# A change to a kernel

A Trainium2 kernel in raw Bass for eight cores. Each change is traced through the code before it is run; then its result is given, and at the end why.

## The inputs

From the reference program:

~~~python
kernel_name = 'mk_recurrent_d1_jaxref_1024_50e3e6'
def setup_inputs(seed: int = 0):
    np.random.seed(seed)
    _w = jnp.asarray
    def _L0_attn_setup():
        import jax, jax.numpy as jnp
        import numpy as np
        N_HEADS = 8
        HEAD_DIM = 128
        D_MODEL = N_HEADS * HEAD_DIM
        B, T = (4, 4096)
        FORGET_LB = 0.9
        RMS_EPS = 1e-06
        def _rmsnorm(x, w):
            var = jnp.mean(x * x, axis=-1, keepdims=True)
            return x * jax.lax.rsqrt(var + RMS_EPS) * w
        key = jax.random.key(seed)
        ks = jax.random.split(key, 4)
        x = jax.random.normal(ks[0], (B, T, D_MODEL), dtype=jnp.float32)
        norm_w = jnp.ones((D_MODEL,), dtype=jnp.float32)
        w_forget = jax.random.normal(ks[1], (D_MODEL, D_MODEL), dtype=jnp.float32) * 0.02
        w_input = jax.random.normal(ks[2], (D_MODEL, D_MODEL), dtype=jnp.float32) * 0.02
        w_output = jax.random.normal(ks[3], (D_MODEL, D_MODEL), dtype=jnp.float32) * 0.02
        return {'x': x, 'norm_w': norm_w, 'w_forget': w_forget, 'w_input': w_input, 'w_output': w_output}
    _L0_attn_in = _L0_attn_setup()
    def _L0_ffn_setup():
        import jax, jax.numpy as jnp
        import numpy as np
        H = 1024
        I = 4096
        E = 4
        LN_EPS = 1e-12
        def _layer_norm(x, gamma, beta, eps=LN_EPS):
            mu = jnp.mean(x, axis=-1, keepdims=True)
            var = jnp.mean(jnp.square(x - mu), axis=-1, keepdims=True)
            return (x - mu) * jax.lax.rsqrt(var + eps) * gamma + beta
        key = jax.random.key(seed)
        ks = jax.random.split(key, 8)
        B, S = (4, 512)
        scale = 0.02
        return {'hidden_states': jax.random.normal(ks[0], (B, S, H), jnp.float32), 'W_router': jax.random.normal(ks[1], (H, E), jnp.float32) * scale, 'W1': jax.random.normal(ks[2], (E, H, I), jnp.float32) * scale, 'b1': jax.random.normal(ks[3], (E, I), jnp.float32) * scale, 'Wo': jax.random.normal(ks[4], (I, H), jnp.float32) * scale, 'bo': jax.random.normal(ks[5], (H,), jnp.float32) * scale, 'ln_gamma': jnp.ones((H,), jnp.float32), 'ln_beta': jnp.zeros((H,), jnp.float32)}
    _L0_ffn_in = _L0_ffn_setup()
    _d = {
        "L0_attn_x": _L0_attn_in["x"],
        "L0_attn_norm_w": _L0_attn_in["norm_w"],
        "L0_attn_w_forget": _L0_attn_in["w_forget"],
        "L0_attn_w_input": _L0_attn_in["w_input"],
        "L0_attn_w_output": _L0_attn_in["w_output"],
        "L0_ffn_W_router": _L0_ffn_in["W_router"],
        "L0_ffn_W1": _L0_ffn_in["W1"],
        "L0_ffn_b1": _L0_ffn_in["b1"],
        "L0_ffn_Wo": _L0_ffn_in["Wo"],
        "L0_ffn_bo": _L0_ffn_in["bo"],
        "L0_ffn_ln_gamma": _L0_ffn_in["ln_gamma"],
        "L0_ffn_ln_beta": _L0_ffn_in["ln_beta"],
    }
    _x0 = _d["L0_attn_x"]
    _d["L0_attn_x"] = jax.random.normal(jax.random.fold_in(jax.random.key(seed), 1), (16, 2048, 1024), dtype=_x0.dtype)
    del _x0
    return _d
~~~

## The kernel

This version passes the check below. Parts that the changes do not touch are left out, as marked.

~~~python
import contextlib
import numpy as np
import concourse.bass as bass
import concourse.mybir as mybir
from concourse.bass_utils import run_bass_kernel_spmd
F32 = mybir.dt.float32
BF16 = mybir.dt.bfloat16
I32 = mybir.dt.int32
AF = mybir.ActivationFunctionType
OP = mybir.AluOpType
AX = mybir.AxisListType
D = 1024
KC = 8
T = 4096
TT = 512
NT = 8
SUB = 4
NB = 32
I_FF = 4096
IC = 32
E = 4
SL = 8
CH = 4
SW = 384
NSLOT = (T + E * (SW - 1)) // SW
SB = SW // 128
NBK = SB * NSLOT
NR = 3
ROW = T + SW
ES = CH * 128
# ... lines 31 to 33 left out
FORGET_LB = 0.9
ROUND = 12582912.0
XG = 12
KB = 1024
OFF_C, OFF_W1, OFF_XT, OFF_ST, OFF_LO = 17 * KB, 31 * KB, 95 * KB, 179 * KB, 206 * KB
W1BANKS = [0, 1, 2, 7, 3, 4]
FC = 3
NWB = len(W1BANKS)
BEGIN = ["T0", "R0", "C", "F", "W", "V0", "O"]
SUMS_FROM = {2: 3, 3: 11, 4: 16, 5: 23, 6: 28, 7: 35}
PE_AT = {q: [] for q in range(NT * KC)}
SUMS_AT = {1: [(1, 0), (1, 1)], 2: [(1, 2), (1, 3)]}
STAT_AT, ROOT_AT, XR_AT, XN_AT = {2: 1}, {3: 1}, {3: [(1, 0)], 4: [(1, 1)]}, {6: (1, 0), 7: (1, 1)}
PE_AT[5] += [("T", 1, 0), ("T", 1, 1)]
PE_AT[6] += [("T", 1, 2), ("T", 1, 3), ("T", 1, 4)]
PE_AT[7] += [("T", 1, 5), ("T", 1, 6), ("T", 1, 7)]
PE_AT[9].append(("R", 1))
for _t, _q in SUMS_FROM.items():
    for _i in range(4):
        SUMS_AT.setdefault(_q + _i, []).append((_t, _i))
        PE_AT[_q + 7 + _i] += [("T", _t, 2 * _i), ("T", _t, 2 * _i + 1)]
    STAT_AT[_q + 3], ROOT_AT[_q + 4] = _t, _t
# ... lines 56 to 59 left out
    PE_AT[8 * _t - 1].append(("V", _t))
PE_AT[50].append(("S", 1))
PE_AT[57].append(("S", 2))
PE_AT[62].append(("S", 3))
SORT_AT = {48: 1, 51: 2, 52: 3, 53: 4, 54: 5, 55: 6, 58: 7, 59: 8, 63: 9}
def counts():
    tr, vl = {}, {}
    for step in BEGIN:
        if step[0] == "T":
            for k in range(KC):
                tr["T", int(step[1]), k] = len(tr)
        elif step[0] in "RV":
            vl[step[0], int(step[1])] = len(vl)
    for q in range(NT * KC):
        if q >= KC:
            tr["Y", q // KC - 1, q % KC] = len(tr)
        for what in PE_AT[q]:
            if what[0] == "T":
                tr[what] = len(tr)
            else:
                vl[what] = len(vl)
    for b in range(NBK):
        if b == 2 * SB:
            for i in range(KC):
                tr["Y", NT - 1, i] = len(tr)
        for i in range(2):
            tr["G", b, i] = len(tr)
    return tr, vl
def build_core():
    nc = bass.Bass("TRN2", target_bir_lowering=False)
    xin = nc.dram_tensor("x", [T, D], F32, kind="ExternalInput").ap()
    wf = nc.dram_tensor("wf", [D, D], F32, kind="ExternalInput").ap()
    wiw = nc.dram_tensor("wiw", [D, D], F32, kind="ExternalInput").ap()
    wow = nc.dram_tensor("wow", [D, D], F32, kind="ExternalInput").ap()
    norw = nc.dram_tensor("norw", [D], F32, kind="ExternalInput").ap()
    wr = nc.dram_tensor("wr", [D, E], F32, kind="ExternalInput").ap()
    w1 = nc.dram_tensor("w1", [E, D, I_FF], F32, kind="ExternalInput").ap()
    b1 = nc.dram_tensor("b1", [E, I_FF], F32, kind="ExternalInput").ap()
    wo = nc.dram_tensor("wo", [I_FF, D], F32, kind="ExternalInput").ap()
    bo = nc.dram_tensor("bo", [D], F32, kind="ExternalInput").ap()
    gam = nc.dram_tensor("gam", [D], F32, kind="ExternalInput").ap()
    bet = nc.dram_tensor("bet", [D], F32, kind="ExternalInput").ap()
    out = nc.dram_tensor("out", [T, D], F32, kind="ExternalOutput").ap()
    xnr = nc.dram_tensor("xnr", [T, D], BF16, kind="Internal").ap()
    ysr = nc.dram_tensor("ysr", [T, D], BF16, kind="Internal").ap()
    inter = nc.dram_tensor("inter", [NT, 128, IC, TT], BF16, kind="Internal").ap()
    at_ = {"c": OFF_C}
    def place(name, shape, dt, off):
        return nc.alloc_sbuf_tensor_at(name, shape, dt, offset=off)
    def cst(name, shape, dt):
        size = int(np.prod(shape[1:])) * (2 if dt == BF16 else 4)
        off = at_["c"]
        at_["c"] = off + (size + 31) // 32 * 32
        assert at_["c"] <= OFF_W1
        return place(name, shape, dt, off)
# ... lines 115 to 126 left out
    norw_cm = cst("norw_cm", [128, KC], F32)
# ... lines 128 to 148 left out
    wfT = place("wfT", [128, KC * D], BF16, OFF_XT)
    woT = place("woT", [128, KC * D], BF16, OFF_XT + 16 * KB)
    xrT = [place("xrT%d" % i, [128, KC * TT], BF16, OFF_XT + 32 * KB + 8 * KB * i) for i in range(4)]
    wi_nat = place("wi_nat", [128, KC * D], BF16, OFF_XT + 48 * KB)
    r_slot = place("r_slot", [128, NB * 2 * NBK], BF16, OFF_XT + 64 * KB)
    r_unit = place("r_unit", [128, NB * 2 * NB], BF16, OFF_XT + 70 * KB)
    f_sb = [place("f_sb%d" % i, [128, TT], F32, OFF_ST + 2 * KB * i) for i in range(4)]
    o_sb = [place("o_sb%d" % i, [128, TT], F32, OFF_ST + 8 * KB + 2 * KB * i) for i in range(4)]
    u_sb = [place("u_sb%d" % i, [128, TT], F32, OFF_ST + 16 * KB + 2 * KB * i) for i in range(2)]
    s_sb = [place("s_sb%d" % i, [128, TT], F32, OFF_ST + 20 * KB + 2 * KB * i) for i in range(2)]
    wow_nat = place("wow_nat", [128, KC * D], BF16, OFF_ST)
    ytm = [place("ytm%d" % h, [128, SUB * TT], BF16, OFF_XT + 74 * KB + 4 * KB * h) for h in range(2)]
    hidx = place("hidx", [128, KC * 128], F32, OFF_ST + 16 * KB)
    wf_nat = place("wf_nat", [128, KC * D], BF16, OFF_LO)
    work = place("work", [128, 512], F32, OFF_ST + 24 * KB)
    bias_step = place("bias_step", [128, NSLOT * IC], F32, OFF_XT + 82 * KB)
    yfm = [place("yfm0", [128, KC * TT], BF16, OFF_LO), place("yfm1", [128, KC * TT], BF16, OFF_LO + 8 * KB)]
# ... lines 166 to 183 left out
    with es:
        bank = [es.enter_context(nc.psum_tensor("bank%d" % i, [128, TT], F32)) for i in range(8)]
        pj = bank[0:3]
        vb = bank[3:5]
        tr = [bank[5].bitcast(BF16), bank[6].bitcast(BF16)]
        wt = [bank[i].bitcast(BF16) for i in range(3)]
        vl = bank[7]
        def sem(name):
            return es.enter_context(nc.semaphore(name))
        d_x = [sem("d_x0"), sem("d_x1")]
        d_wr, d_wi = sem("d_wr"), sem("d_wi")
        d_wf, d_wo = [sem("d_wf0"), sem("d_wf1")], [sem("d_wo0"), sem("d_wo1")]
# ... lines 196 to 205 left out
        v_cst, v_norm, v_y, v_wv = sem("v_cst"), sem("v_norm"), sem("v_y"), sem("v_wv")
# ... lines 207 to 210 left out
        a_acc, a_root, a_g, a_rms = sem("a_acc"), sem("a_root"), sem("a_g"), sem("a_rms")
        tr_R, tr_F = [sem("tr_R0"), sem("tr_R1")], [sem("tr_F0"), sem("tr_F1")]
        vl_R, vl_F = sem("vl_R"), sem("vl_F")
        pj_R, pj_F = [sem("pj_R%d" % i) for i in range(3)], [sem("pj_F%d" % i) for i in range(3)]
        vb_R, vb_F = [sem("vb_R0"), sem("vb_R1")], [sem("vb_F0"), sem("vb_F1")]
        cs_R, wv_R = sem("cs_R"), sem("wv_R")
        wt_R, wt_F = [sem("wt_R%d" % i) for i in range(3)], [sem("wt_F%d" % i) for i in range(3)]
        w_R, w_F = [sem("w_R%d" % i) for i in range(NWB)], [sem("w_F%d" % i) for i in range(NWB)]
        u_R = sem("u_R")
        TR, VL = counts()
        def nth(n, of):
            return n // of + 1
        def g_of(s, ch, j):
            if s == 0 and ch < FC:
                return FC * j + ch
            return (s * CH + ch) * NSLOT + j
        NG1 = SL * CH * NSLOT
        def stored(r, rows):
            return 16 * len(range(r, rows, NR))
        with nc.Block() as block:
            @block.sync
            def _(sy):
                def load_x(t):
                    if t >= 2:
                        sy.wait_ge(v_norm, t - 1)
                    sy.dma_start(
                        out=x_buf[t % 2][:, :].rearrange("p (s d) -> p s d", s=SUB),
                        in_=xin[t * TT:(t + 1) * TT, :].rearrange("(s p) d -> p s d", p=128),
                    ).then_inc(d_x[t % 2], 16)
                def store_xn(t):
                    sy.wait_ge(v_norm, t + 1)
                    sy.dma_start(
                        out=xnr[t * TT:(t + 1) * TT, :].rearrange("(s p) d -> p s d", p=128),
                        in_=xn[:, :].rearrange("p (s d) -> p s d", s=SUB),
                    ).then_inc(d_xn, 16)
                def store_y(t, h):
                    for i in (4 * h + 2, 4 * h + 3):
                        n = TR["Y", t, i]
                        sy.wait_ge(tr_F[n % 2], nth(n, 2))
                    sy.dma_start(
                        out=ysr[t * TT:(t + 1) * TT, h * TT:(h + 1) * TT].rearrange("(s p) d -> p s d", p=128),
                        in_=ytm[h][:, :].rearrange("p (s d) -> p s d", s=SUB),
                    ).then_inc(d_y[h], 16)
                load_x(0)
                sy.dma_start(out=b1nat[:, :], in_=b1[:, :].rearrange("e (c p) -> (e c) p", p=128)).then_inc(d_cst, 16)
                sy.dma_start(out=nornat[:, :], in_=norw[:].rearrange("(k p) -> k p", p=128)).then_inc(d_cst, 16)
                store_xn(0)
                sy.wait_ge(d_wo[0], 16)
                load_x(1)
                sy.wait_ge(d_wo[1], 16)
                load_x(2)
                for q in range(NT * KC):
                    if q in XN_AT and XN_AT[q][1] == 1:
                        t = XN_AT[q][0]
                        store_xn(t)
                        if t + 2 < NT:
# ... lines 267 to 274 left out
                for c in range(IC):
                    last = g_of(c // CH, c % CH, NSLOT - 1)
                    sy.wait_ge(w_F[last % NWB], nth(last, NWB))
                    sy.dma_start(
                        out=inter[:, :, c, :].rearrange("t p n -> p t n"),
# ... lines 280 to 297 left out
                for t in range(1, NT):
                    for h in range(2):
                        if t >= 2:
                            sy.wait_ge(u_R, 4 * (t - 1))
                        sy.dma_start(out=it[t % 2][h][:, :], in_=inter[t, :, 16 * h:16 * h + 16, :]).then_inc(d_it[t % 2][h], 16)
                sy.wait_ge(d_out[0], 16 * (NB // 2))
                sy.wait_ge(d_out[1], 16 * (NB // 2))
            @block.gpsimd
            def _(g):
# ... lines 307 to 313 left out
                g.drain().then_inc(g_prep, 1)
                g.dma_start(out=wr_bf[:, :].rearrange("p (k e) -> p k e", k=KC),
                            in_=wr[:, :].rearrange("(k p) e -> p k e", p=128)).then_inc(d_wr, 16)
                for h in range(2):
                    g.dma_start(out=wf_nat[:, h * 4 * D:(h + 1) * 4 * D].rearrange("p (j k) -> p j k", j=4),
                                in_=wf[h * TT:(h + 1) * TT, :].rearrange("(j p) k -> p j k", p=128)).then_inc(d_wf[h], 16)
                g.dma_start(out=wi_nat[:, :].rearrange("p (j k) -> p j k", j=KC),
                            in_=wiw[:, :].rearrange("(j p) k -> p j k", p=128)).then_inc(d_wi, 16)
                for h in range(2):
                    g.dma_start(out=wow_nat[:, h * 4 * D:(h + 1) * 4 * D].rearrange("p (j k) -> p j k", j=4),
                                in_=wow[h * TT:(h + 1) * TT, :].rearrange("(j p) k -> p j k", p=128)).then_inc(d_wo[h], 16)
                def fmax(n):
                    gf = 2 * n
                    g.wait_ge(pj_F[gf % 3], nth(gf, 3))
                    g.tensor_scalar(f_sb[n % 4][:, :], f_sb[n % 4][:, :], 2.0, FORGET_LB, OP.min, OP.max).then_inc(g_fmax, 1)
                def gather(b):
                    if b == 0:
                        g.wait_ge(v_idx, 1)
                        g.wait_ge(d_xn, 16 * NT)
                    if b >= XG:
                        last = TR["G", b - XG, 1]
                        g.wait_ge(tr_R[last % 2], nth(last, 2))
                    g.indirect_dma_start(
                        out=xg[b % XG][:, :], out_offset=None, in_=xnr[:, :],
                        in_offset=bass.IndirectOffsetOnAxis(ap=idx_s[:, b:b + 1], axis=0),
                    ).then_inc(d_g[b % XG], 16)
                def load_rows(s, k):
                    g.dma_start(
                        out=w1k[s % 2][k][:, :].rearrange("p (e i) -> p e i", e=E),
                        in_=w1[:, k * 128:(k + 1) * 128, s * ES:(s + 1) * ES].rearrange("e p i -> p e i"),
                    ).then_inc(d_w1[s % 2], 16)
                def load_w1(s):
                    for k in range(KC):
                        load_rows(s, k)
# ... lines 348 to 393 left out
                def scatter(n):
                    g.wait_ge(v_o, n + 1)
                    g.indirect_dma_start(out=out[:, :], out_offset=bass.IndirectOffsetOnAxis(ap=idx_u[:, n:n + 1], axis=0),
                                         in_=zv[n % 2][:, :], in_offset=None).then_inc(d_out[n % 2], 16)
                for h in range(2):
                    g.wait_ge(d_y[h], 16 * NT)
                for n in range(3):
                    gather_unit(n)
# ... lines 402 to 413 left out
                g.wait_ge(d_out[1], 16 * (NB // 2))
            @block.tensor
            def _(te):
                def fill_tr(n):
                    if n >= 2:
                        te.wait_ge(tr_F[n % 2], n // 2)
                def emptied_tr(last):
                    te.wait_ge(tr_F[last % 2], nth(last, 2))
                    te.wait_ge(tr_F[(last - 1) % 2], nth(last - 1, 2))
                def fill_vl(step):
                    if VL[step] >= 1:
                        te.wait_ge(vl_F, VL[step])
                def do_T(t, k):
                    n = TR["T", t, k]
                    te.wait_ge(v_xr, t + 1)
                    fill_tr(n)
                    for sub in range(SUB):
                        ins = te.transpose(tr[n % 2][:, sub * 128:(sub + 1) * 128],
                                           xr[t % 2][:, sub * D + k * 128:sub * D + (k + 1) * 128], ident_bf[:, :])
                    ins.then_inc(tr_R[n % 2], 1)
                def do_R(t):
                    emptied_tr(TR["T", t, KC - 1])
                    if t == 0:
                        te.wait_ge(d_wr, 16)
                    fill_vl(("R", t))
                    for sub in range(SUB):
                        for k in range(KC):
                            ins = te.matmul(vl[:, sub * E:(sub + 1) * E],
                                            xrT[t % 4][:, k * TT + sub * 128:k * TT + (sub + 1) * 128],
                                            wr_bf[:, k * E:(k + 1) * E], start=(k == 0), stop=(k == KC - 1))
                    ins.then_inc(vl_R, 1)
                def do_wT(step, nat, landed):
                    for h in range(2):
                        te.wait_ge(landed[h], 16)
                        for k in range(KC):
                            n = (16 if step == "O" else 0) + KC * h + k
                            if n >= 3:
                                te.wait_ge(wt_F[n % 3], n // 3)
                            for i in range(4):
                                j = 4 * h + i
                                ins = te.transpose(wt[n % 3][:, i * 128:(i + 1) * 128],
                                                   nat[:, j * D + k * 128:j * D + (k + 1) * 128], ident_bf[:, :])
                            ins.then_inc(wt_R[n % 3], 1)
                def do_C():
                    te.wait_ge(d_cst, 32)
                    te.transpose(vb[0][:, 0:128], b1nat[:, :], ident_f[:, :])
                    te.transpose(vb[0][:, 128:128 + KC], nornat[:, :], ident_f[0:KC, 0:KC]).then_inc(cs_R, 1)
                def do_W():
                    te.wait_ge(d_wi, 16)
                    for k in range(KC):
                        for h in range(KC):
                            ins = te.matmul(vb[1][:, k * KC + h:k * KC + h + 1],
                                            wi_nat[:, h * D + k * 128:h * D + (k + 1) * 128], ones_bf[:, 0:1],
                                            start=True, stop=True)
                    ins.then_inc(wv_R, 1)
                def do_V(t):
                    fill_vl(("V", t))
                    if t == 0:
                        te.wait_ge(v_wv, 1)
                    else:
                        emptied_tr(TR["T", t, KC - 1])
                    for k in range(KC):
                        ins = te.matmul(vl[:, :], wvp[:, k * 128:(k + 1) * 128], xrT[t % 4][:, k * TT:(k + 1) * TT],
                                        start=(k == 0), stop=(k == KC - 1))
                    ins.then_inc(vl_R, 1)
                def do_Y(t, i):
                    h, sub = i // 4, i % 4
                    te.wait_ge(v_y, KC * t + 4 * (h + 1))
                    n = TR["Y", t, i]
                    fill_tr(n)
                    for j in range(4):
                        c = 4 * h + j
                        ins = te.transpose(tr[n % 2][:, j * 128:(j + 1) * 128],
                                           yfm[t % 2][:, c * TT + sub * 128:c * TT + (sub + 1) * 128], ident_bf[:, :])
                    ins.then_inc(tr_R[n % 2], 1)
                def do_S(i):
                    fill_vl(("S", i))
# ... lines 491 to 494 left out
                    else:
                        te.wait_ge(v_pos, i - 1)
                        of, nh = (r_slot, NBK) if i == 2 else (r_unit, NB)
                        for b in range(NB):
                            ins = te.matmul(vl[:, 0:2 * nh], oh_lo[:, b * 128:(b + 1) * 128],
                                            of[:, b * 2 * nh:(b + 1) * 2 * nh], start=(b == 0), stop=(b == NB - 1))
                    ins.then_inc(vl_R, 1)
                def do_chunk(q):
                    t, c = q // KC, q % KC
                    for which, wT in ((0, wfT), (1, woT)):
                        g_ = 2 * q + which
                        if g_ >= 3:
                            te.wait_ge(pj_F[g_ % 3], g_ // 3)
                        for k in range(KC):
                            ins = te.matmul(pj[g_ % 3][:, :], wT[:, k * D + c * 128:k * D + (c + 1) * 128],
                                            xrT[t % 4][:, k * TT:(k + 1) * TT], start=(k == 0), stop=(k == KC - 1))
                        ins.then_inc(pj_R[g_ % 3], 1)
                    if c == 0:
                        te.wait_ge(vl_F, VL["V", t] + 1)
                    if q >= 2:
                        te.wait_ge(vb_F[q % 2], q // 2)
                    te.matmul(vb[q % 2][:, :], sel_bf[:, c * 128:(c + 1) * 128], vs_bf[t % 2][:, :],
                              start=True, stop=True).then_inc(vb_R[q % 2], 1)
                    if t > 0:
                        do_Y(t - 1, c)
                    for what in PE_AT[q]:
                        if what[0] == "T":
                            do_T(what[1], what[2])
                        elif what[0] == "R":
                            do_R(what[1])
                        elif what[0] == "V":
                            do_V(what[1])
                        else:
                            do_S(what[1])
                te.wait_ge(v_cst, 1)
                for k in range(KC):
                    do_T(0, k)
                do_R(0)
                do_C()
                do_wT("F", wf_nat, d_wf)
                do_W()
                do_V(0)
                do_wT("O", wow_nat, d_wo)
                for n in range(29, 32):
                    te.wait_ge(wt_F[n % 3], nth(n, 3))
                er = []
                for q in range(NT * KC):
                    do_chunk(q)
                    if q >= 57:
                        for j in range(2 * (q - 57), 2 * (q - 57) + 2):
                            r = te.alloc_register("expert%d" % j)
                            te.reg_load(r, eoff_i[0:1, j:j + 1])
                            er.append(r)
                def do_G(j, h):
                    b = SB * j + h
                    te.wait_ge(d_g[b % XG], 16 * (b // XG + 1))
                    for kq in range(2):
                        n = TR["G", b, kq]
                        fill_tr(n)
                        for q in range(4):
                            k = 4 * kq + q
                            ins = te.transpose(tr[n % 2][:, q * 128:(q + 1) * 128],
                                               xg[b % XG][:, k * 128:(k + 1) * 128], ident_bf[:, :])
                        ins.then_inc(tr_R[n % 2], 1)
                for i in range(3):
                    last = 2 * KC * NT - 1 - i
                    te.wait_ge(pj_F[last % 3], nth(last, 3))
                te.wait_ge(vl_F, len(VL))
                def first(s, ch, j):
                    n = g_of(s, ch, j)
                    if n >= NWB:
                        te.wait_ge(w_F[n % NWB], n // NWB)
                    elif n >= 4:
                        te.wait_ge(vb_F[n - 4], NT * KC // 2)
                    v = bass.RuntimeValue.of_register_unchecked(
                        er[j], min_val=0, max_val=3 * ES, guaranteed_mod_val=0, out_of_modulus=1 << s)
                    held = []
                    if ch > 0:
                        v = v + ch * 128
                        held.append(te.to_reg(v))
                    held.append(te.to_reg(v * 2))
                    for k in range(KC):
                        ins = te.matmul(bank[W1BANKS[n % NWB]][:, 0:SW], w1k[s % 2][k][:, bass.ds(v, 128)],
                                        xT[:, (j * KC + k) * SW:(j * KC + k + 1) * SW],
                                        start=(k == 0), stop=(k == KC - 1))
                        te.free_register(bass.RegisterHandle(name=ins.ins.ins[1].regref, engine=te.engine))
                    ins.then_inc(w_R[n % NWB], 1)
                    for r in held:
                        te.free_register(r)
# ... lines 584 to 605 left out
                def second(u, c, half, b):
                    return te.matmul(bank[2 * (u % 4) + half][:, :],
                                     it[b][c // 16][:, (c % 16) * TT + (u % 4) * 128:(c % 16) * TT + (u % 4) * 128 + 128],
                                     wo_sb[c // 16][:, (c % 16) * D + half * TT:(c % 16) * D + (half + 1) * TT],
                                     start=(c == 0), stop=(c == IC - 1))
# ... lines 611 to 649 left out
            def _(sc):
# ... lines 651 to 664 left out
                def root(t):
                    sc.wait_ge(v_var, t + 1)
                    sc.activation(stt[t % 2][:, 20:28], stt[t % 2][:, 20:28], AF.Sqrt).then_inc(a_root, 1)
                def ev_T(t, k):
                    n = TR["T", t, k]
                    sc.wait_ge(tr_R[n % 2], nth(n, 2))
                    sc.copy(xrT[t % 4][:, k * TT:(k + 1) * TT], tr[n % 2][:, 0:TT]).then_inc(tr_F[n % 2], 1)
                def ev_wT(step, dst):
                    for i in range(1, 16, 2):
                        n = i + (16 if step == "O" else 0)
                        h, k = i // KC, i % KC
                        sc.wait_ge(wt_R[n % 3], nth(n, 3))
                        sc.activation(dst[:, k * D + h * TT:k * D + (h + 1) * TT], wt[n % 3][:, 0:TT], AF.Identity,
                                      scale=norw_cm[:, k:k + 1]).then_inc(wt_F[n % 3], 1)
                def ev_R(t):
                    sc.wait_ge(vl_R, VL["R", t] + 1)
                    sc.copy(lg_all[:, t * SUB * E:(t + 1) * SUB * E], vl[:, 0:SUB * E]).then_inc(vl_F, 1)
                def ev_V(t):
                    sc.wait_ge(vl_R, VL["V", t] + 1)
                    sc.copy(vs_bf[t % 2][:, :], vl[:, :]).then_inc(vl_F, 1)
                def ev_Y(t, i):
                    h, sub = i // 4, i % 4
                    if t > 0 and sub == 0:
                        sc.wait_ge(d_y[h], 16 * t)
                    n = TR["Y", t, i]
                    sc.wait_ge(tr_R[n % 2], nth(n, 2))
                    sc.copy(ytm[h][:, sub * TT:(sub + 1) * TT], tr[n % 2][:, 0:TT]).then_inc(tr_F[n % 2], 1)
                def do_chunk(q):
                    for which, dst in ((0, f_sb), (1, o_sb)):
                        g_ = 2 * q + which
                        sc.wait_ge(pj_R[g_ % 3], nth(g_, 3))
                        if q >= 4 and which == 0:
                            sc.wait_ge(v_y, q - 3)
                        sc.activation(dst[q % 4][:, :], pj[g_ % 3][:, :], AF.Sigmoid).then_inc(pj_F[g_ % 3], 1)
                    if q >= KC:
                        ev_Y(q // KC - 1, q % KC)
                    for what in PE_AT[q]:
                        if what[0] == "T":
                            ev_T(what[1], what[2])
                        elif what[0] == "R":
                            ev_R(what[1])
                        elif what[0] == "V":
                            ev_V(what[1])
                    for tile_part in SUMS_AT.get(q, []):
                        sums(*tile_part)
                    if q in ROOT_AT:
                        root(ROOT_AT[q])
                for part in range(4):
                    sums(0, part)
                root(0)
                for k in range(KC):
                    ev_T(0, k)
                ev_R(0)
                sc.wait_ge(v_cm, 1)
                ev_wT("F", wfT)
                ev_V(0)
                ev_wT("O", woT)
                for q in range(NT * KC):
                    do_chunk(q)
                def ev_G(j, h, half):
                    n = TR["G", SB * j + h, half]
                    if j == 12 and h == 0:
                        for i in range(2):
                            sc.wait_ge(d_y[i], 16 * NT)
                    sc.wait_ge(tr_R[n % 2], nth(n, 2))
                    sc.copy(xT[:, j * KC * SW:(j + 1) * KC * SW].rearrange("p (k n) -> p k n", k=KC)
                            [:, 4 * half:4 * half + 4, h * 128:(h + 1) * 128],
                            tr[n % 2][:, 0:TT].rearrange("p (k n) -> p k n", k=4)).then_inc(tr_F[n % 2], 1)
                for h in range(SB):
                    for half in range(2):
# ... lines 735 to 754 left out
            def _(v):
                def stat(t):
                    q = stt[t % 2]
                    v.wait_ge(a_acc, t + 1)
                    v.tensor_scalar(q[:, 8:12], q[:, 0:4], 1.0 / D, None, OP.mult)
                    v.drain()
                    v.scalar_tensor_tensor(q[:, 12:16], q[:, 8:12], -1.0, q[:, 8:12], OP.mult, OP.mult)
                    v.drain()
                    v.scalar_tensor_tensor(q[:, 16:20], q[:, 4:8], 1.0 / D, q[:, 12:16], OP.mult, OP.add)
                    v.drain()
                    v.tensor_scalar(q[:, 20:24], q[:, 16:20], EPS1, None, OP.add)
                    v.tensor_scalar(q[:, 24:28], q[:, 16:20], 1.0 + EPS2, EPS1 * EPS2, OP.mult, OP.add)
                    v.drain().then_inc(v_var, 1)
                def make_xr(t, half):
                    q = stt[t % 2]
                    if half == 0:
                        v.wait_ge(a_root, t + 1)
                        v.reciprocal(q[:, 20:28], q[:, 20:28])
                        v.drain()
                        if t >= 2:
                            for k in (KC - 2, KC - 1):
                                last = TR["T", t - 2, k]
                                v.wait_ge(tr_R[last % 2], nth(last, 2))
                    for sub in (2 * half, 2 * half + 1):
                        v.tensor_scalar(xr[t % 2][:, sub * D:(sub + 1) * D], x_buf[t % 2][:, sub * D:(sub + 1) * D],
                                        q[:, 8 + sub:9 + sub], q[:, 24 + sub:25 + sub], OP.subtract, OP.mult)
                    if half == 1:
                        v.drain().then_inc(v_xr, 1)
                def make_xn(t, half):
                    q = stt[t % 2]
                    if t >= 1 and half == 0:
                        v.wait_ge(d_xn, 16 * t)
                    for sub in (2 * half, 2 * half + 1):
                        v.tensor_scalar(xn[:, sub * D:(sub + 1) * D], x_buf[t % 2][:, sub * D:(sub + 1) * D],
                                        q[:, 8 + sub:9 + sub], q[:, 20 + sub:21 + sub], OP.subtract, OP.mult)
                    if half == 1:
                        v.drain().then_inc(v_norm, 1)
                def ev_wT(step, dst):
                    for i in range(0, 16, 2):
                        n = i + (16 if step == "O" else 0)
                        h, k = i // KC, i % KC
                        v.wait_ge(wt_R[n % 3], nth(n, 3))
                        v.tensor_scalar(dst[:, k * D + h * TT:k * D + (h + 1) * TT], wt[n % 3][:, 0:TT],
                                        norw_cm[:, k:k + 1], None, OP.mult).then_inc(wt_F[n % 3], 1)
                def do_chunk(n):
                    t, c = n // KC, n % KC
                    go = 2 * n + 1
                    v.wait_ge(vb_R[n % 2], nth(n, 2))
                    v.wait_ge(g_fmax, n + 1)
                    v.scalar_tensor_tensor(u_sb[n % 2][:, :], f_sb[n % 4][:, :], 1.0, vb[n % 2][:, :],
                                           OP.subtract, OP.mult).then_inc(vb_F[n % 2], 1)
                    v.drain()
                    v.tensor_tensor_scan(s_sb[n % 2][:, :], f_sb[n % 4][:, :], u_sb[n % 2][:, :],
                                         0.0 if t % 4 == 0 else carry[:, c:c + 1], OP.mult, OP.add)
                    v.drain()
                    v.wait_ge(pj_F[go % 3], nth(go, 3))
                    if t >= 2 and c == 0:
                        for i in (KC - 2, KC - 1):
                            last = TR["Y", t - 2, i]
                            v.wait_ge(tr_R[last % 2], nth(last, 2))
                    v.tensor_copy(carry[:, c:c + 1], s_sb[n % 2][:, TT - 1:TT])
                    v.tensor_tensor(yfm[t % 2][:, c * TT:(c + 1) * TT], o_sb[n % 4][:, :], s_sb[n % 2][:, :],
                                    OP.mult).then_inc(v_y, 1)
                    if n in STAT_AT:
                        stat(STAT_AT[n])
                    for tile_half in XR_AT.get(n, []):
                        make_xr(*tile_half)
                    if n in XN_AT:
                        make_xn(*XN_AT[n])
                    if n in SORT_AT:
                        sort_part[SORT_AT[n]]()
# ... lines 826 to 930 left out
                def places():
                    v.tensor_tensor(oh_lo[:, :].rearrange("p (b m) -> p b m", b=NB),
                                    iota_bf[:, :].rearrange("p (o m) -> p o m", o=1).broadcast_to([128, NB, 128]),
                                    lo_bf.rearrange("p (b o) -> p b o", o=1).broadcast_to([128, NB, 128]), OP.is_equal)
                    v.drain()
# ... lines 936 to 946 left out
                def ids(dst, nh):
                    v.tensor_copy(pre[:, 0:nh], vl[:, nh:2 * nh])
                    v.drain()
                    v.scalar_tensor_tensor(dst, vl[:, 0:nh], 128.0, pre[:, 0:nh], OP.mult, OP.add)
                    v.drain().then_inc(vl_F, 1)
                def sort5():
                    digits(spos)
                    places()
                def sort6():
                    blocks(r_slot, NBK)
                def sort7():
                    v.wait_ge(vl_R, VL["S", 2] + 1)
                    ids(idx_s[:, :], NBK)
                    v.drain().then_inc(v_idx, 1)
                    digits(pos)
                    places()
                def sort8():
                    blocks(r_unit, NB)
# ... lines 965 to 986 left out
                v.tensor_scalar(tri_bf[:, :], iota_f[:, :], pidx[:, :], None, OP.is_gt)
                v.tensor_scalar(sel_bf[:, :], hidx[:, :], pidx[:, :], -1.0, OP.is_equal, OP.mult)
                v.drain().then_inc(v_cst, 1)
                stat(0)
                for half in range(2):
                    make_xr(0, half)
                for half in range(2):
                    make_xn(0, half)
                v.wait_ge(cs_R, 1)
                v.tensor_copy(b1cm[:, :], vb[0][:, 0:128])
                v.tensor_copy(norw_cm[:, :], vb[0][:, 128:128 + KC])
                v.drain().then_inc(v_cm, 1)
                ev_wT("F", wfT)
                v.wait_ge(wv_R, 1)
                v.tensor_tensor(wvp[:, :].rearrange("p (k m) -> p k m", k=KC)[:, :, 0:KC],
                                vb[1][:, 0:KC * KC].rearrange("p (k h) -> p k h", k=KC),
                                norw_cm[:, :].rearrange("p (k o) -> p k o", o=1).broadcast_to([128, KC, KC]), OP.mult)
                v.drain().then_inc(v_wv, 1)
                ev_wT("O", woT)
                for n in range(NT * KC):
                    do_chunk(n)
                for b in range(SB, NBK):
                    n, j, h = TR["G", b, 0], b // SB, b % SB
                    if b == 12 * SB:
                        for i in range(2):
                            v.wait_ge(d_y[i], 16 * NT)
                    v.wait_ge(tr_R[n % 2], nth(n, 2))
                    v.tensor_copy(xT[:, j * KC * SW:(j + 1) * KC * SW].rearrange("p (k n) -> p k n", k=KC)
                                  [:, 0:4, h * 128:(h + 1) * 128],
                                  tr[n % 2][:, 0:TT].rearrange("p (k n) -> p k n", k=4)).then_inc(tr_F[n % 2], 1)
                for r in range(NR):
                    v.wait_ge(d_st[r], stored(r, IC))
# ... lines 1019 to 1060 left out
_NC_CACHE = {}
# ... lines 1062 to 1091 left out
~~~

## The check

Each version is built for the chip and then run in the instruction-level simulator with its race detector on. The run must end, and the outputs must be finite and agree with the reference within bounds. A version can fail by a data race, a semaphore race, a deadlock, NaN or inf, wrong values, a read of memory that it has not written, or a refusal by the build. The simulator fills memory that was never written with NaN and refuses most reads of bytes that still belong to an earlier tile.

## Change 1, to the kernel above

~~~diff
--- before.py
+++ after.py
@@ -39,14 +39,13 @@
 W1BANKS = [0, 1, 2, 7, 3, 4]
 FC = 3
 NWB = len(W1BANKS)
-BEGIN = ["T0", "R0", "C", "F", "W", "V0", "O"]
-SUMS_FROM = {2: 3, 3: 11, 4: 16, 5: 23, 6: 28, 7: 35}
+EARLY = 4
+SUMS_FROM = {2: 5, 3: 11, 4: 16, 5: 23, 6: 28, 7: 35}
 PE_AT = {q: [] for q in range(NT * KC)}
-SUMS_AT = {1: [(1, 0), (1, 1)], 2: [(1, 2), (1, 3)]}
-STAT_AT, ROOT_AT, XR_AT, XN_AT = {2: 1}, {3: 1}, {3: [(1, 0)], 4: [(1, 1)]}, {6: (1, 0), 7: (1, 1)}
-PE_AT[5] += [("T", 1, 0), ("T", 1, 1)]
-PE_AT[6] += [("T", 1, 2), ("T", 1, 3), ("T", 1, 4)]
-PE_AT[7] += [("T", 1, 5), ("T", 1, 6), ("T", 1, 7)]
+SUMS_AT = {3: [(1, 0), (1, 1)], 4: [(1, 2), (1, 3)]}
+STAT_AT, ROOT_AT, XR_AT, XN_AT = {2: 1}, {5: 1}, {3: [(1, 0)], 4: [(1, 1)]}, {6: (1, 0), 7: (1, 1)}
+PE_AT[6] += [("T", 1, 0), ("T", 1, 1), ("T", 1, 2)]
+PE_AT[7] += [("T", 1, 3), ("T", 1, 4), ("T", 1, 5), ("T", 1, 6), ("T", 1, 7)]
 PE_AT[9].append(("R", 1))
 for _t, _q in SUMS_FROM.items():
     for _i in range(4):
@@ -63,13 +62,17 @@
 PE_AT[62].append(("S", 3))
 SORT_AT = {48: 1, 51: 2, 52: 3, 53: 4, 54: 5, 55: 6, 58: 7, 59: 8, 63: 9}
 def counts():
-    tr, vl = {}, {}
-    for step in BEGIN:
-        if step[0] == "T":
-            for k in range(KC):
-                tr["T", int(step[1]), k] = len(tr)
-        elif step[0] in "RV":
-            vl[step[0], int(step[1])] = len(vl)
+    tr, vl, pjn = {}, {("R", 0): 0, ("V", 0): 1}, {}
+    for k in range(KC):
+        tr["T", 0, k] = len(tr)
+    for step, which in (("F", "f"), ("O", "o")):
+        for i in range(16):
+            pjn[step, i] = len(pjn)
+        for q in range(EARLY):
+            pjn[which, q] = len(pjn)
+    for q in range(EARLY, NT * KC):
+        pjn["f", q] = len(pjn)
+        pjn["o", q] = len(pjn)
     for q in range(NT * KC):
         if q >= KC:
             tr["Y", q // KC - 1, q % KC] = len(tr)
@@ -84,7 +87,7 @@
                 tr["Y", NT - 1, i] = len(tr)
         for i in range(2):
             tr["G", b, i] = len(tr)
-    return tr, vl
+    return tr, vl, pjn
 def build_core():
     nc = bass.Bass("TRN2", target_bir_lowering=False)
     xin = nc.dram_tensor("x", [T, D], F32, kind="ExternalInput").ap()
@@ -156,7 +159,7 @@
     o_sb = [place("o_sb%d" % i, [128, TT], F32, OFF_ST + 8 * KB + 2 * KB * i) for i in range(4)]
     u_sb = [place("u_sb%d" % i, [128, TT], F32, OFF_ST + 16 * KB + 2 * KB * i) for i in range(2)]
     s_sb = [place("s_sb%d" % i, [128, TT], F32, OFF_ST + 20 * KB + 2 * KB * i) for i in range(2)]
-    wow_nat = place("wow_nat", [128, KC * D], BF16, OFF_ST)
+    wow_nat = place("wow_nat", [128, KC * D], BF16, OFF_W1 + 48 * KB)
     ytm = [place("ytm%d" % h, [128, SUB * TT], BF16, OFF_XT + 74 * KB + 4 * KB * h) for h in range(2)]
     hidx = place("hidx", [128, KC * 128], F32, OFF_ST + 16 * KB)
     wf_nat = place("wf_nat", [128, KC * D], BF16, OFF_LO)
@@ -214,10 +217,9 @@
         pj_R, pj_F = [sem("pj_R%d" % i) for i in range(3)], [sem("pj_F%d" % i) for i in range(3)]
         vb_R, vb_F = [sem("vb_R0"), sem("vb_R1")], [sem("vb_F0"), sem("vb_F1")]
         cs_R, wv_R = sem("cs_R"), sem("wv_R")
-        wt_R, wt_F = [sem("wt_R%d" % i) for i in range(3)], [sem("wt_F%d" % i) for i in range(3)]
         w_R, w_F = [sem("w_R%d" % i) for i in range(NWB)], [sem("w_F%d" % i) for i in range(NWB)]
         u_R = sem("u_R")
-        TR, VL = counts()
+        TR, VL, PJ = counts()
         def nth(n, of):
             return n // of + 1
         def g_of(s, ch, j):
@@ -255,9 +257,11 @@
                 sy.dma_start(out=b1nat[:, :], in_=b1[:, :].rearrange("e (c p) -> (e c) p", p=128)).then_inc(d_cst, 16)
                 sy.dma_start(out=nornat[:, :], in_=norw[:].rearrange("(k p) -> k p", p=128)).then_inc(d_cst, 16)
                 store_xn(0)
-                sy.wait_ge(d_wo[0], 16)
+                sy.wait_ge(d_wi, 16)
+                for i in range(13, 16):
+                    n = PJ["O", i]
+                    sy.wait_ge(pj_R[n % 3], nth(n, 3))
                 load_x(1)
-                sy.wait_ge(d_wo[1], 16)
                 load_x(2)
                 for q in range(NT * KC):
                     if q in XN_AT and XN_AT[q][1] == 1:
@@ -317,13 +321,13 @@
                 for h in range(2):
                     g.dma_start(out=wf_nat[:, h * 4 * D:(h + 1) * 4 * D].rearrange("p (j k) -> p j k", j=4),
                                 in_=wf[h * TT:(h + 1) * TT, :].rearrange("(j p) k -> p j k", p=128)).then_inc(d_wf[h], 16)
-                g.dma_start(out=wi_nat[:, :].rearrange("p (j k) -> p j k", j=KC),
-                            in_=wiw[:, :].rearrange("(j p) k -> p j k", p=128)).then_inc(d_wi, 16)
                 for h in range(2):
                     g.dma_start(out=wow_nat[:, h * 4 * D:(h + 1) * 4 * D].rearrange("p (j k) -> p j k", j=4),
                                 in_=wow[h * TT:(h + 1) * TT, :].rearrange("(j p) k -> p j k", p=128)).then_inc(d_wo[h], 16)
+                g.dma_start(out=wi_nat[:, :].rearrange("p (j k) -> p j k", j=KC),
+                            in_=wiw[:, :].rearrange("(j p) k -> p j k", p=128)).then_inc(d_wi, 16)
                 def fmax(n):
-                    gf = 2 * n
+                    gf = PJ["f", n]
                     g.wait_ge(pj_F[gf % 3], nth(gf, 3))
                     g.tensor_scalar(f_sb[n % 4][:, :], f_sb[n % 4][:, :], 2.0, FORGET_LB, OP.min, OP.max).then_inc(g_fmax, 1)
                 def gather(b):
@@ -417,6 +421,9 @@
                 def fill_tr(n):
                     if n >= 2:
                         te.wait_ge(tr_F[n % 2], n // 2)
+                def fill_pj(n):
+                    if n >= 3:
+                        te.wait_ge(pj_F[n % 3], n // 3)
                 def emptied_tr(last):
                     te.wait_ge(tr_F[last % 2], nth(last, 2))
                     te.wait_ge(tr_F[(last - 1) % 2], nth(last - 1, 2))
@@ -446,14 +453,13 @@
                     for h in range(2):
                         te.wait_ge(landed[h], 16)
                         for k in range(KC):
-                            n = (16 if step == "O" else 0) + KC * h + k
-                            if n >= 3:
-                                te.wait_ge(wt_F[n % 3], n // 3)
+                            n = PJ[step, KC * h + k]
+                            fill_pj(n)
                             for i in range(4):
                                 j = 4 * h + i
                                 ins = te.transpose(wt[n % 3][:, i * 128:(i + 1) * 128],
                                                    nat[:, j * D + k * 128:j * D + (k + 1) * 128], ident_bf[:, :])
-                            ins.then_inc(wt_R[n % 3], 1)
+                            ins.then_inc(pj_R[n % 3], 1)
                 def do_C():
                     te.wait_ge(d_cst, 32)
                     te.transpose(vb[0][:, 0:128], b1nat[:, :], ident_f[:, :])
@@ -499,22 +505,24 @@
                             ins = te.matmul(vl[:, 0:2 * nh], oh_lo[:, b * 128:(b + 1) * 128],
                                             of[:, b * 2 * nh:(b + 1) * 2 * nh], start=(b == 0), stop=(b == NB - 1))
                     ins.then_inc(vl_R, 1)
-                def do_chunk(q):
+                def proj(q, which, wT):
                     t, c = q // KC, q % KC
-                    for which, wT in ((0, wfT), (1, woT)):
-                        g_ = 2 * q + which
-                        if g_ >= 3:
-                            te.wait_ge(pj_F[g_ % 3], g_ // 3)
-                        for k in range(KC):
-                            ins = te.matmul(pj[g_ % 3][:, :], wT[:, k * D + c * 128:k * D + (c + 1) * 128],
-                                            xrT[t % 4][:, k * TT:(k + 1) * TT], start=(k == 0), stop=(k == KC - 1))
-                        ins.then_inc(pj_R[g_ % 3], 1)
+                    n = PJ[which, q]
+                    fill_pj(n)
+                    for k in range(KC):
+                        ins = te.matmul(pj[n % 3][:, :], wT[:, k * D + c * 128:k * D + (c + 1) * 128],
+                                        xrT[t % 4][:, k * TT:(k + 1) * TT], start=(k == 0), stop=(k == KC - 1))
+                    ins.then_inc(pj_R[n % 3], 1)
+                def heads(q):
+                    t, c = q // KC, q % KC
                     if c == 0:
                         te.wait_ge(vl_F, VL["V", t] + 1)
                     if q >= 2:
                         te.wait_ge(vb_F[q % 2], q // 2)
                     te.matmul(vb[q % 2][:, :], sel_bf[:, c * 128:(c + 1) * 128], vs_bf[t % 2][:, :],
                               start=True, stop=True).then_inc(vb_R[q % 2], 1)
+                def others(q):
+                    t, c = q // KC, q % KC
                     if t > 0:
                         do_Y(t - 1, c)
                     for what in PE_AT[q]:
@@ -532,14 +540,27 @@
                 do_R(0)
                 do_C()
                 do_wT("F", wf_nat, d_wf)
+                for i in range(13, 16):
+                    te.wait_ge(pj_F[PJ["F", i] % 3], nth(PJ["F", i], 3))
+                for q in range(EARLY):
+                    proj(q, "f", wfT)
+                do_wT("O", wow_nat, d_wo)
+                for i in range(13, 16):
+                    te.wait_ge(pj_F[PJ["O", i] % 3], nth(PJ["O", i], 3))
+                for q in range(EARLY):
+                    proj(q, "o", woT)
                 do_W()
                 do_V(0)
-                do_wT("O", wow_nat, d_wo)
-                for n in range(29, 32):
-                    te.wait_ge(wt_F[n % 3], nth(n, 3))
+                for q in range(EARLY - 1):
+                    heads(q)
                 er = []
-                for q in range(NT * KC):
-                    do_chunk(q)
+                for q in range(EARLY, NT * KC):
+                    proj(q, "f", wfT)
+                    proj(q, "o", woT)
+                    if q == EARLY:
+                        heads(EARLY - 1)
+                    heads(q)
+                    others(q)
                     if q >= 57:
                         for j in range(2 * (q - 57), 2 * (q - 57) + 2):
                             r = te.alloc_register("expert%d" % j)
@@ -557,7 +578,7 @@
                                                xg[b % XG][:, k * 128:(k + 1) * 128], ident_bf[:, :])
                         ins.then_inc(tr_R[n % 2], 1)
                 for i in range(3):
-                    last = 2 * KC * NT - 1 - i
+                    last = len(PJ) - 1 - i
                     te.wait_ge(pj_F[last % 3], nth(last, 3))
                 te.wait_ge(vl_F, len(VL))
                 def first(s, ch, j):
@@ -671,11 +692,11 @@
                     sc.copy(xrT[t % 4][:, k * TT:(k + 1) * TT], tr[n % 2][:, 0:TT]).then_inc(tr_F[n % 2], 1)
                 def ev_wT(step, dst):
                     for i in range(1, 16, 2):
-                        n = i + (16 if step == "O" else 0)
+                        n = PJ[step, i]
                         h, k = i // KC, i % KC
-                        sc.wait_ge(wt_R[n % 3], nth(n, 3))
+                        sc.wait_ge(pj_R[n % 3], nth(n, 3))
                         sc.activation(dst[:, k * D + h * TT:k * D + (h + 1) * TT], wt[n % 3][:, 0:TT], AF.Identity,
-                                      scale=norw_cm[:, k:k + 1]).then_inc(wt_F[n % 3], 1)
+                                      scale=norw_cm[:, k:k + 1]).then_inc(pj_F[n % 3], 1)
                 def ev_R(t):
                     sc.wait_ge(vl_R, VL["R", t] + 1)
                     sc.copy(lg_all[:, t * SUB * E:(t + 1) * SUB * E], vl[:, 0:SUB * E]).then_inc(vl_F, 1)
@@ -689,13 +710,13 @@
                     n = TR["Y", t, i]
                     sc.wait_ge(tr_R[n % 2], nth(n, 2))
                     sc.copy(ytm[h][:, sub * TT:(sub + 1) * TT], tr[n % 2][:, 0:TT]).then_inc(tr_F[n % 2], 1)
-                def do_chunk(q):
-                    for which, dst in ((0, f_sb), (1, o_sb)):
-                        g_ = 2 * q + which
-                        sc.wait_ge(pj_R[g_ % 3], nth(g_, 3))
-                        if q >= 4 and which == 0:
-                            sc.wait_ge(v_y, q - 3)
-                        sc.activation(dst[q % 4][:, :], pj[g_ % 3][:, :], AF.Sigmoid).then_inc(pj_F[g_ % 3], 1)
+                def gate(q, which, dst):
+                    n = PJ[which, q]
+                    sc.wait_ge(pj_R[n % 3], nth(n, 3))
+                    if q >= 4 and which == "f":
+                        sc.wait_ge(v_y, q - 3)
+                    sc.activation(dst[q % 4][:, :], pj[n % 3][:, :], AF.Sigmoid).then_inc(pj_F[n % 3], 1)
+                def others(q):
                     if q >= KC:
                         ev_Y(q // KC - 1, q % KC)
                     for what in PE_AT[q]:
@@ -717,10 +738,17 @@
                 ev_R(0)
                 sc.wait_ge(v_cm, 1)
                 ev_wT("F", wfT)
+                for q in range(EARLY):
+                    gate(q, "f", f_sb)
+                ev_wT("O", woT)
+                for q in range(EARLY):
+                    gate(q, "o", o_sb)
                 ev_V(0)
-                ev_wT("O", woT)
                 for q in range(NT * KC):
-                    do_chunk(q)
+                    if q >= EARLY:
+                        gate(q, "f", f_sb)
+                        gate(q, "o", o_sb)
+                    others(q)
                 def ev_G(j, h, half):
                     n = TR["G", SB * j + h, half]
                     if j == 12 and h == 0:
@@ -791,14 +819,14 @@
                         v.drain().then_inc(v_norm, 1)
                 def ev_wT(step, dst):
                     for i in range(0, 16, 2):
-                        n = i + (16 if step == "O" else 0)
+                        n = PJ[step, i]
                         h, k = i // KC, i % KC
-                        v.wait_ge(wt_R[n % 3], nth(n, 3))
+                        v.wait_ge(pj_R[n % 3], nth(n, 3))
                         v.tensor_scalar(dst[:, k * D + h * TT:k * D + (h + 1) * TT], wt[n % 3][:, 0:TT],
-                                        norw_cm[:, k:k + 1], None, OP.mult).then_inc(wt_F[n % 3], 1)
+                                        norw_cm[:, k:k + 1], None, OP.mult).then_inc(pj_F[n % 3], 1)
                 def do_chunk(n):
                     t, c = n // KC, n % KC
-                    go = 2 * n + 1
+                    go = PJ["o", n]
                     v.wait_ge(vb_R[n % 2], nth(n, 2))
                     v.wait_ge(g_fmax, n + 1)
                     v.scalar_tensor_tensor(u_sb[n % 2][:, :], f_sb[n % 4][:, :], 1.0, vb[n % 2][:, :],
@@ -990,19 +1018,19 @@
                 stat(0)
                 for half in range(2):
                     make_xr(0, half)
-                for half in range(2):
-                    make_xn(0, half)
                 v.wait_ge(cs_R, 1)
                 v.tensor_copy(b1cm[:, :], vb[0][:, 0:128])
                 v.tensor_copy(norw_cm[:, :], vb[0][:, 128:128 + KC])
                 v.drain().then_inc(v_cm, 1)
                 ev_wT("F", wfT)
+                for half in range(2):
+                    make_xn(0, half)
+                ev_wT("O", woT)
                 v.wait_ge(wv_R, 1)
                 v.tensor_tensor(wvp[:, :].rearrange("p (k m) -> p k m", k=KC)[:, :, 0:KC],
                                 vb[1][:, 0:KC * KC].rearrange("p (k h) -> p k h", k=KC),
                                 norw_cm[:, :].rearrange("p (k o) -> p k o", o=1).broadcast_to([128, KC, KC]), OP.mult)
                 v.drain().then_inc(v_wv, 1)
-                ev_wT("O", woT)
                 for n in range(NT * KC):
                     do_chunk(n)
                 for b in range(SB, NBK):
~~~

### Trace

1. Hunks in order.
 - Schedule tables: `BEGIN` goes, `EARLY = 4` arrives. Tile 1's sums move to q=3,4, its root to 5, its transposes to 6,7. `SUMS_FROM[2]` goes 3→5.
 - `counts()`: adds `pjn`, one numbering for fills of banks 0–2.
 - `wow_nat`: `OFF_ST` → `OFF_W1 + 48 * KB` (16 KiB, up to `OFF_XT`).
 - Semaphores: `wt_R/wt_F` removed, their work goes to `pj_R/pj_F`.
 - Sync: `load_x(1)` waits on `d_wi` and `pj_R`; both `d_wo` waits go.
 - GpSimd: `wi_nat` loads last; `fmax` uses `PJ["f", n]`.
 - Tensor: `do_chunk` splits into `proj`, `heads`, `others`; f 0–3 precede step O, o 0–3 follow it, then W and V0.
 - Scalar and Vector: matching reorder. `make_xn(0)` moves behind `ev_wT("F")`, and `ev_wT("O")` ahead of the `wv_R` read.

2. Numbering. F is 0–15, f0–f3 are 16–19, O is 20–35, o0–o3 are 36–39, f4=40, o4=41, f5=42, o63=159. `len(PJ)` is 160. Tensor issues in just that order. The `tr` and `vl` tables still begin T0 at 0–7, R0=0, V0=1, as issued.

3. Do banks 0–2 stay safe with two kinds of fill? `fill_pj(n)` waits `pj_F[n % 3] >= n // 3`. For n=16: slot 1, value 5, meaning 1,4,7,10,13 emptied. For n=20: slot 2, value 6, whose last increment is n=17, gate f1. For n=40: slot 1, value 13, last is n=37, o1. For n=159: slot 0, value 53, last is n=156. Fill n+3 cannot start before n is emptied, so the increments of each `pj_F` slot come one at a time, although Scalar (odd i) and Vector (even i) both raise it. No bank has two users at once, and no wait can be met by another slot's turn.

4. Are the weights complete before `proj`? After F the waits are n=13,14,15: slots 1,2,0 at 5,5,6. All sixteen evictions of `wfT` are covered. After O: n=33,34,35 at 12 on slots 0,1,2, covering `woT`. `xrT[0]` is complete since `do_R(0)` called `emptied_tr(7)`. `norw_cm` is written before `v_cm`, which Scalar awaits, and Vector wrote it itself with a drain.

5. Start-up cycle? Tensor at O n=20 needs gate f1; Scalar runs f0–f3 right after `ev_wT("F")`. Vector has only `make_xn(0)` between F and O, which waits on nothing at t=0. Scalar's `ev_V(0)` follows gates o0–o3; Tensor's `do_V(0)` follows proj o0–o3 and waits `v_wv`, which Vector raises after `ev_wT("O")` and `wv_R`. Every order agrees.

6. Does `heads(0)` overwrite `vb[0]` before the constants are copied out? `heads(0)` waits `vl_F >= 2`, from `ev_V(0)`, after `do_V(0)`, after `v_wv`, after Vector's copies and its drain. The same chain covers `vb[1]` for `heads(1)`. `heads(2)` waits `vb_F[0] >= 1`, chunk 0.

7. Early gates write `f_sb[0..3]` while `wow_nat` is still to be transposed. The old address shared these bytes; the new one does not. `hidx` at `OFF_ST + 16 KB` is shared with `u_sb`, which Vector writes only after its own read and drain. Gate f4 waits `v_y >= 1`, raised by chunk 0's last read of `f_sb[0]`'s scan and of `o_sb[0]`.

8. New home of `wow_nat`. Which buffer shares it? The placements of `x_buf`, `xr`, `xn` and `w1k` are left out, so no overlap can be read off. Tile 0's users of that region (`x_buf[0]`, `xr[0]`, `xn`) have no wait against the load; if one lies there it would collide. What prints is consistent with `x_buf[1]`: `load_x(1)` waits `pj_R` for n=33,34,35 at 12 each, i.e. all of O's reads done. `xr[1]` comes after `x_buf[1]` lands, so it is guarded too.

9. `wi_nat` occupies `xrT[2]` and `xrT[3]`. `do_W` waits `d_wi`, and T2 is first evicted at q=12, long after `wv_R`. `do_C`'s order is unchanged.

10. Suspicion: `STAT_AT` still has `{2: 1}` while the sums moved to q=3,4. Vector chunk 2 waits `a_acc >= 2` in `stat(1)`. Scalar must pass gate 4: `v_y >= 1` is met, and `pj_R` for 40, 41 needs proj 4. Tensor runs heads 0–2, then proj 4, ahead of `heads(3)`; n=40 needs o1 and n=41 needs o2. `heads(2)` needs chunk 0 only. So `sums(1,3)` is reached while Vector stands in chunk 2. The odd-looking placement of `heads(EARLY - 1)` does not matter here.

11. Next, chunk 3: `make_xr(1,0)` waits `a_root >= 2`, `root(1)` at Scalar q=5. Gate f5 needs `v_y >= 2`: met. Proj 5 follows `heads(3)` (`vb_F[1] >= 1`), `heads(4)` (`vb_F[0] >= 2`, raised at chunk 2's first instruction). n=42 needs o3, n=43 needs f4. At q=5 Scalar first runs `sums(2,0)`; its body is left out, but `load_x(2)` needs only `v_norm >= 1`, from `make_xn(0)`. Then `v_var >= 2` is met by chunk 2's `stat`. No cycle shows.

12. q=6: `heads(6)` needs `vb_F[0] >= 3`, chunk 4's first op, whose `heads(4)` is issued. T(1,0) waits `v_xr >= 2`, raised by `make_xr(1,1)` in that chunk. T(1,2) is n=10, needing n=8 evicted by Scalar's `others(6)`, in the same list order. q=7: five transposes, then V1 waits `emptied_tr`. The q=0–3 `others` that Tensor skips are empty in `PE_AT`; Scalar's q=3 holds only sums.

13. Tile 2: sums at 5–8, `stat` at chunk 8, root at 9, T at 12–15, before V2 at 15. Scalar at q=8 needs gate 8 (`v_y >= 5`) and Y(0,0), after `heads(8)` (`vb_F[0] >= 4`, chunk 6): all earlier than chunk 8's stat. Spacing to tile 3 is 6, wider than the 5 used elsewhere; its XR/XN lines are left out.

14. Late waits. `go = PJ["o", n]`: n=0 gives 36, slot 0 at 13. `gf` for n=0 is 16, slot 1 at 6. Tensor's closing waits take 159,158,157, releasing banks 0–2 for `first`. No printed line still names `wt_R` or `wt_F`.

15. Weighing. The riskiest new access is the `wow_nat` load at `OFF_W1 + 48 * KB` against `x_buf[1]`; the `sy.wait_ge(pj_R[n % 3], nth(n, 3))` loop closes it as far as printed lines show. The stale-looking `STAT_AT` resolves through Tensor's order. The residue is the unseen placement. The forecast is a pass.

Verdict before the run: it passes the check (chance of passing: 82 in 100).

### Result

The version passed the check. It also gave the right result on a Trainium2 chip.

## Why change 1 passed

A near version failed with a data race:

~~~text
RaceCondition: Single-core race (core 0)
WRITE(f_sb0_101) without proper synchronization with prior op WRITE(wow_nat_113) that updates d_wo0 to 16, but this WRITE only waited on d_wo0 >= 0. The prior op is SDMA packets on SWDGE queue 0 (qPoolDynamic) engines 0,1,2,3,4,5,6,7,8,9,10,11,12,13,14,15 (#3 on engine 0).
Prior Instruction I-373 :  PL DMACopy out=[dt.bfloat16@wow_nat_113_set:[[8192, 128], [1024, 4], [1, 1024]]] in=[dt.float32@wow_set:[[1024, 128], [131072, 4], [1, 1024]]] queue=qPoolDynamic mode=Copy oob_is_err=True cce_op=AluOpType.bypass single_packet=False ant_dge_precooked=False  update:S[d_wo0]+=16
[cut]
~~~

From that version to this one:

~~~diff
--- before.py
+++ after.py
@@ -160,5 +160,5 @@
     u_sb = [place("u_sb%d" % i, [128, TT], F32, OFF_ST + 16 * KB + 2 * KB * i) for i in range(2)]
     s_sb = [place("s_sb%d" % i, [128, TT], F32, OFF_ST + 20 * KB + 2 * KB * i) for i in range(2)]
-    wow_nat = place("wow_nat", [128, KC * D], BF16, OFF_ST)
+    wow_nat = place("wow_nat", [128, KC * D], BF16, OFF_W1 + 48 * KB)
     ytm = [place("ytm%d" % h, [128, SUB * TT], BF16, OFF_XT + 74 * KB + 4 * KB * h) for h in range(2)]
     hidx = place("hidx", [128, KC * 128], F32, OFF_ST + 16 * KB)
@@ -259,4 +259,7 @@
                 store_xn(0)
                 sy.wait_ge(d_wi, 16)
+                for i in range(13, 16):
+                    n = PJ["O", i]
+                    sy.wait_ge(pj_R[n % 3], nth(n, 3))
                 load_x(1)
                 load_x(2)
~~~

The easiest break is the early forget gate. `f_sb` (four tiles of 2 KiB at `OFF_ST`) and `o_sb` (8 KiB above it) fill exactly the 16 KiB that `wow_nat` held in the kernel before.

There, Tensor ran `do_wT("O", wow_nat, d_wo)` before every projection. The wait on `d_wo`, the transposes, and `pj_R` therefore put each gate after the load.

Now Tensor issues `proj(q, "f", wfT)` for q=0–3 before step O, and Scalar runs `gate(q, "f", f_sb)` ahead of `ev_wT("O", woT)`. Nothing on that path waits for `d_wo`. The near version's message names this pair: a write of `f_sb0` that "only waited on d_wo0 >= 0" against the DMA into `wow_nat`. The writing instruction is cut; it is likely gate f0.

`wow_nat = place("wow_nat", ..., OFF_W1 + 48 * KB)` separates the bytes: 79 to 95 KiB, against `OFF_ST` at 179 KiB.

The added `pj_R` loop makes `load_x(1)` wait until fills 33, 34 and 35 reach 12, so all O transposes have read `wow_nat`. That suggests `x_buf[1]` lies there, but its placement is left out; the new address without that loop is not run.

The deciding rule, from code and message: a writer of shared bytes must be ordered behind the load's completion, for instance by a wait chain back to the load's semaphore.

The trace in hindsight. Step 7 decided it: early gates write `f_sb[0..3]` while `wow_nat` is still to be read, and the new address no longer shares those bytes. Step 13 is false in "wider than the 5 used elsewhere": the other gaps in `SUMS_FROM` are 5, 7, 5 and 7, so 6 is not outside their range. The remaining counts hold on recount.

Step 8's overlap with `x_buf[1]`, and step 15's choice of it as the riskiest access, rest on left-out placements. The pass settles for the checker that no tile 0 buffer collides with the load, and that the startup order does not deadlock. Steps 11 and 13 also leaned on the left-out `sums` body and XR/XN lines.

To carry over. When a reorder lets an engine write a buffer earlier, check every other name placed on the same bytes and whether the new path still waits for that name's load and last read. When the load is moved instead, repeat the check at its new address.
